# Start-up reordering (weight loads, stacked-weight build, value-buffer clearing, output-projection set-up) and a one-unit shift of the FFN routing schedule

A Trainium2 kernel in raw Bass, reviewed for correctness before it was run.

## The reference

~~~python
import numpy as np
import jax
import jax.numpy as jnp
def _softmax(x, axis=-1):
    return jax.nn.softmax(x, axis=axis)
def _gelu(x):
    return jax.nn.gelu(x, approximate=True)
def _silu(x):
    return jax.nn.silu(x)
def _sigmoid(x):
    return jax.nn.sigmoid(x)
def _layernorm(x, axis=-1, eps=1e-05):
    m = jnp.mean(x, axis=axis, keepdims=True)
    v = jnp.var(x, axis=axis, keepdims=True)
    return (x - m) / jnp.sqrt(v + eps)
def _scatter_add(tgt, idx, src, axis=0):
    return tgt.at[idx].add(src)
def _segment_sum(src, seg, n):
    return jax.ops.segment_sum(src, seg, n)
kernel_name = 'mk_xattn_ffn_d1_seqx_r8_fb1ef3'
def setup_inputs(seed: int=0):
    np.random.seed(seed)
    _w = jnp.asarray
    def _rec_inputs():
        import jax
        import jax.numpy as jnp
        _rk = jax.random.key(seed)
        x = -0.0002928 + 1 * jax.random.normal(jax.random.fold_in(_rk, 1), (16, 128, 128), jnp.float32)
        _lenS = 128 - jax.random.randint(jax.random.fold_in(_rk, 7), (16,), 0, max(1, 128 // 4) + 1, jnp.int32)
        _lenS2 = 128 - jax.random.randint(jax.random.fold_in(_rk, 8), (16,), 0, max(1, 128 // 4) + 1, jnp.int32)
        _ctx_1024P = jax.random.normal(jax.random.fold_in(_rk, 11), (16, 16, 128), jnp.float32)
        _ctx_1024c = jax.random.dirichlet(jax.random.fold_in(_rk, 511), 0.3 * jnp.ones((16,), jnp.float32), (16, 128))
        _ctx_1024t = jnp.einsum('bsk,bkd->bsd', _ctx_1024c, _ctx_1024P)
        _ctx_1024t = _ctx_1024t * jax.lax.rsqrt(jnp.mean(jnp.square(_ctx_1024t)) + 1e-12) * 0.953939
        ctx_1024 = -1.39393e-06 + 0.999914 * (_ctx_1024t + 0.3 * jax.random.normal(jax.random.fold_in(_rk, 611), (16, 128, 128), jnp.float32))
        _validS = jnp.arange(128)[None, :] < _lenS[:, None]
        _validS2 = jnp.arange(128)[None, :] < _lenS2[:, None]
        _causal = jnp.tril(jnp.ones((128, 128), dtype=bool))
        mask_BxS2_if1 = jnp.where(jnp.ones((16, 128), dtype=bool), 1, 0).astype(jnp.int32)
        return (x, ctx_1024, mask_BxS2_if1)
    x, ctx_1024, mask_BxS2_if1 = _rec_inputs()
    def _L0_xattn_setup():
        import jax, jax.numpy as jnp
        import numpy as np
        D_MODEL = 128
        NUM_HEADS = 16
        HEAD_DIM = D_MODEL // NUM_HEADS
        MASK_FUTURE = False
        NEG_INF = -1000000000.0
        def _split_heads(x):
            B, L, _ = x.shape
            return x.reshape(B, L, NUM_HEADS, HEAD_DIM).transpose(0, 2, 1, 3)
        key = jax.random.key(seed)
        ks = jax.random.split(key, 8)
        B, L = (2, 256)
        q = jax.random.normal(ks[0], (B, L, D_MODEL), dtype=jnp.float32)
        k = jax.random.normal(ks[1], (B, L, D_MODEL), dtype=jnp.float32)
        v = jax.random.normal(ks[2], (B, L, D_MODEL), dtype=jnp.float32)
        attention_mask = jnp.ones((B, L), dtype=jnp.int32)
        s = 1.0 / np.sqrt(D_MODEL)
        Wq = jax.random.normal(ks[3], (D_MODEL, D_MODEL), dtype=jnp.float32) * s
        Wk = jax.random.normal(ks[4], (D_MODEL, D_MODEL), dtype=jnp.float32) * s
        Wv = jax.random.normal(ks[5], (D_MODEL, D_MODEL), dtype=jnp.float32) * s
        Wo = jax.random.normal(ks[6], (D_MODEL, D_MODEL), dtype=jnp.float32) * s
        return {'q': q, 'k': k, 'v': v, 'attention_mask': attention_mask, 'Wq': Wq, 'Wk': Wk, 'Wv': Wv, 'Wo': Wo}
    _L0_xattn_all = _L0_xattn_setup()
    _L0_xattn_in = {k: v for k, v in _L0_xattn_all.items() if k in ('Wq', 'Wk', 'Wv', 'Wo')}
    del _L0_xattn_all
    def _L0_ffn_setup():
        import jax, jax.numpy as jnp
        import numpy as np
        TOP_K = 2
        key = jax.random.key(seed)
        k0, k1, k2, k3, k4 = jax.random.split(key, 5)
        B, S, H, I, E = (1, 512, 128, 256, 8)
        hidden_states = jax.random.normal(k0, (B, S, H), dtype=jnp.float32)
        wg = jax.random.normal(k1, (E, H), dtype=jnp.float32) * 0.02
        w1 = jax.random.normal(k2, (E, I, H), dtype=jnp.float32) * 0.02
        w3 = jax.random.normal(k3, (E, I, H), dtype=jnp.float32) * 0.02
        w2 = jax.random.normal(k4, (E, H, I), dtype=jnp.float32) * 0.02
        return {'hidden_states': hidden_states, 'wg': wg, 'w1': w1, 'w3': w3, 'w2': w2}
    _L0_ffn_all = _L0_ffn_setup()
    _L0_ffn_in = {k: v for k, v in _L0_ffn_all.items() if k in ('wg', 'w1', 'w3', 'w2')}
    del _L0_ffn_all
    return {'x': x, 'ctx_1024': ctx_1024, 'mask_BxS2_if1': mask_BxS2_if1, 'L0_xattn_Wq': _L0_xattn_in['Wq'], 'L0_xattn_Wk': _L0_xattn_in['Wk'], 'L0_xattn_Wv': _L0_xattn_in['Wv'], 'L0_xattn_Wo': _L0_xattn_in['Wo'], 'L0_ffn_wg': _L0_ffn_in['wg'], 'L0_ffn_w1': _L0_ffn_in['w1'], 'L0_ffn_w3': _L0_ffn_in['w3'], 'L0_ffn_w2': _L0_ffn_in['w2']}
def reference(x, ctx_1024, mask_BxS2_if1, L0_xattn_Wq, L0_xattn_Wk, L0_xattn_Wv, L0_xattn_Wo, L0_ffn_wg, L0_ffn_w1, L0_ffn_w3, L0_ffn_w2):
    import jax
    import jax.numpy as jnp
    def _L0_xattn_ref(q, k, v, attention_mask, Wq, Wk, Wv, Wo):
        import jax, jax.numpy as jnp
        import numpy as np
        D_MODEL = 128
        NUM_HEADS = 16
        HEAD_DIM = D_MODEL // NUM_HEADS
        MASK_FUTURE = False
        NEG_INF = -1000000000.0
        def _split_heads(x):
            B, L, _ = x.shape
            return x.reshape(B, L, NUM_HEADS, HEAD_DIM).transpose(0, 2, 1, 3)
        B, Lq, _ = q.shape
        Lk = k.shape[1]
        Q = _split_heads(q @ Wq.T)
        K = _split_heads(k @ Wk.T)
        V = _split_heads(v @ Wv.T)
        scale = HEAD_DIM ** 0.5
        scores = jnp.einsum('bhqd,bhkd->bhqk', Q, K) / scale
        mask = (attention_mask == 0)[:, None, None, :]
        scores = jnp.where(mask, NEG_INF, scores)
        if MASK_FUTURE:
            fut = jnp.triu(jnp.ones((Lq, Lk), dtype=bool), k=1)
            scores = jnp.where(fut[None, None], NEG_INF, scores)
        attn = jax.nn.softmax(scores, axis=-1)
        out = jnp.einsum('bhqk,bhkd->bhqd', attn, V)
        out = out.transpose(0, 2, 1, 3).reshape(B, Lq, D_MODEL)
        return out @ Wo.T
    def _L0_ffn_ref(hidden_states, wg, w1, w3, w2):
        import jax, jax.numpy as jnp
        import numpy as np
        TOP_K = 2
        orig_shape = hidden_states.shape
        H = orig_shape[-1]
        E = wg.shape[0]
        x = hidden_states.reshape(-1, H)
        router_logits = x @ wg.T
        probs = jax.nn.softmax(router_logits, axis=-1)
        topk_w, topk_idx = jax.lax.top_k(probs, TOP_K)
        topk_w = topk_w / jnp.sum(topk_w, axis=-1, keepdims=True)
        expert_w = jnp.sum(jax.nn.one_hot(topk_idx, E, dtype=x.dtype) * topk_w[..., None], axis=1)
        h1 = jnp.einsum('th,eih->tei', x, w1)
        h3 = jnp.einsum('th,eih->tei', x, w3)
        y = jnp.einsum('tei,ehi->teh', jax.nn.silu(h1) * h3, w2)
        out = jnp.einsum('te,teh->th', expert_w, y)
        return out.reshape(orig_shape)
    x = x + _L0_xattn_ref(_layernorm(x, axis=-1), ctx_1024, ctx_1024, mask_BxS2_if1, L0_xattn_Wq, L0_xattn_Wk, L0_xattn_Wv, L0_xattn_Wo)
    x = x + _L0_ffn_ref(_layernorm(x, axis=-1), L0_ffn_wg, L0_ffn_w1, L0_ffn_w3, L0_ffn_w2)
    return x
_drawn_inputs = setup_inputs
def setup_inputs(seed=0):
    import zlib
    import numpy as np
    out = dict(_drawn_inputs(seed))
    spreads = {}
    factors = {'L0_ffn_wg': 8.0, 'L0_ffn_w1': 8.0, 'L0_ffn_w3': 8.0, 'L0_ffn_w2': 8.0}
    for name, (base, spread) in spreads.items():
        noise = np.random.default_rng([zlib.crc32(name.encode()), seed]).standard_normal(out[name].shape)
        drawn = base * np.exp(spread * noise) if base else spread * noise
        out[name] = jnp.asarray(drawn.astype(out[name].dtype))
    for name, factor in factors.items():
        out[name] = (out[name] * factor).astype(out[name].dtype)
    return out
~~~

## The kernel before

This version passed the check below.

Parts that the change does not touch are left out, as marked.

~~~python
from contextlib import ExitStack
import numpy as np
import concourse.bass as bass
from concourse import mybir
F32 = mybir.dt.float32
F32R = mybir.dt.float32r
I32 = mybir.dt.int32
ALU = mybir.AluOpType
ACT = mybir.ActivationFunctionType
X = mybir.AxisListType.X
P = 128
B, S, D = 16, 128, 128
H, HD = 16, 8
NG, NJ = 4, 4
R = 32
QB = 4
NQ = B // QB
T = QB * S
E, I = 8, 256
NB = E * I // P
SCALE = float(HD) ** -0.5
NEG = -1.0e9 / SCALE
EPS = 1e-5
LAG = 4
RH = 6
SH = 3
# ... lines 27 to 30 left out
C_ID, C_CQ, C_CK, C_ONE, C_HEAD, C_BATCH, C_EXP, C_LOW, C_BIAS, C_N = 0, 128, 129, 130, 132, 148, 152, 160, 224, 352
# ... lines 32 to 51 left out
WORK_BANKS, STACK_BANKS = (6, 7), (0, 1, 6, 7)
def last_fills(tick):
# ... lines 54 to 62 left out
    if tick == 13:
        fills.append(("ewT", 0))
    return fills
def unit_fills(n):
    q, k = divmod(n, NB)
    fills = []
    if 2 <= q + 1 < NQ and k == 1:
        fills.append(("x2T", q + 1))
    if q + 1 < NQ and k == 3:
        fills.append(("lg", q + 1))
    if q and k == LAG + 2:
        fills.append(("yT", q - 1))
    if q + 1 < NQ and k == 12:
        fills.append(("ewT", q + 1))
    return fills
def slot_order():
    order = ["w", "wo"]
    for u in range(NQ):
        order += [("cT", u), ("xT", u)]
        if u:
            order += [("MT", u - 1)]
        order += [("V", u)] + [("st", u, k) for k in range(2 * NG)]
    order += [("MT", NQ - 1), ("x2T", 0)]
    for tick in range(NG * (QB + 1)):
        order += last_fills(tick)
    for n in range(NQ * NB):
        order += unit_fills(n)
    order += [("yT", NQ - 1)]
    slot, bank_of, turn, used = {}, {}, {}, {}
    alternate = 0
    for n, name in enumerate(order):
        if name[0] == "st" or name[0] == "W" and name[1] < NB // 2:
            bank = STACK_BANKS[name[-1] % 4]
# ... lines 96 to 102 left out
STACKS = [(0, 0), (0, 1), (1, 0), (1, 1), (1, 2), (1, 3), (0, 2), (0, 3)]
NS = len(STACKS)
def program(nc, x, ctx_in, mask, Wq, Wk, Wv, Wo, wg, w1, w3, w2, consts, out):
    slot, bank_of, turn = slot_order()
    with ExitStack() as stack:
        def sb(name, shape, dt=F32):
            return stack.enter_context(nc.sbuf_tensor(name, shape, dt))
        def sem(name):
            return stack.enter_context(nc.semaphore(name))
# ... lines 112 to 166 left out
        def bd_slot(k, n):
            return bd[:, 3 * (1 - k) + n % 3, :].rearrange("p (g j q) -> p g j q", g=NG, j=NJ)
        wt = bd[:, :, :].rearrange("p w (k c) -> p w k c", k=NB)
        w3_lo = st[:, 0, 1, :, :].rearrange("p g (m c) -> p (g m) c", c=P)
        wt_hi = [wt[:, 0], wt[:, 2], wt[:, 4]]
        wt_lo = [wt[:, 1], w3_lo, wt[:, 5]]
        raw = [raw13[:, 0, :], raw13[:, 1, :], ctx_all[:, :, :].rearrange("p b d -> p (b d)")]
        sel_e = nokeep[:, :, :].rearrange("p a (e c) -> p (a e) c", c=P)
        wo_p = ck[:, 0:P]
        y_sb = cT
        o_sb = ck[:, :].rearrange("p (b d) -> p b d", b=QB)
        gt, eq = (keep[:, 0, k * QB * E * E:(k + 1) * QB * E * E].rearrange("p (b e f) -> p b e f", b=QB, e=E) for k in range(2))
        ewT = [x_hi, x_lo]
        flat = st[:, :, :, :, :].rearrange("p a b g t -> p (a b g) t")
        x2_hi = [flat[:, k, :] for k in range(2)]
# ... lines 182 to 189 left out
        bank = [stack.enter_context(nc.psum_tensor(f"bank{k}", [P, 512], F32)) for k in range(8)]
        def work_bank(name):
            return bank[bank_of[name]]
        s1 = [bank[0], bank[1]]
        s2 = [bank[2], bank[3]]
        ob = [bank[4], bank[5]]
        h1 = [bank[0], bank[1]]
        h3 = [bank[2], bank[3]]
        eb, yb = bank[4], bank[5]
        in_c, in_w, in_wg, in_w13, in_w2 = sem("in_c"), sem("in_w"), sem("in_wg"), sem("in_w13"), sem("in_w2")
        in_x = [sem(f"in_x{k}") for k in range(NQ)]
        in_ctx = [sem(f"in_ctx{k}") for k in range(NQ)]
        in_mask = [sem(f"in_mask{k}") for k in range(NQ)]
        out_done = sem("out_done")
        work_full = sem("work_full")
        work_taken = {k: sem(f"work_taken{k}") for k in STACK_BANKS}
        dve_done = sem("dve_done")
        pool_done = sem("pool_done")
        wT_hi_ready = sem("wT_hi_ready")
        wo_p_ready = sem("wo_p_ready")
        ws_ready = sem("ws_ready")
        setup_ready = sem("setup_ready")
        sel_ready = sem("sel_ready")
        mask_ready = sem("mask_ready")
        var_ready = sem("var_ready")
        rstd_ready = sem("rstd_ready")
        xn_ready = sem("xn_ready")
# ... lines 217 to 238 left out
        ysb_ready = sem("ysb_ready")
        def into_sbuf(name):
            return work_taken[bank_of[name]]
        def taken(engine, name):
            engine.wait_ge(into_sbuf(name), turn[name] + 1)
        def stacks_in(engine, u, is_k):
            for k, (kind, _) in enumerate(STACKS):
                if kind == is_k:
                    taken(engine, ("st", u, k))
        def diagonal_in(engine, k, n):
            engine.wait_ge((kbd_ready if k else qbd_ready)[n % 3], 16 * NJ * (n // 3 + 1))
        x_d = x.rearrange("(u b) s d -> u s b d", b=QB)
        ctx_d = ctx_in.rearrange("(u b) s d -> u s b d", b=QB)
        out_d = out.rearrange("(u b) s d -> u s b d", b=QB)
        mask_d = mask.rearrange("(u b) s -> u (b s)", b=QB)
        block = stack.enter_context(nc.Block())
        @block.sync
        def _(sp):
            def load(u):
                sp.dma_start(x_all[:, QB * u:QB * (u + 1), :], x_d[u]).then_inc(in_x[u], 16)
                sp.dma_start(ctx_all[:, QB * u:QB * (u + 1), :], ctx_d[u]).then_inc(in_ctx[u], 16)
            load(0)
            sp.dma_start(cst[:, :], consts).then_inc(in_c, 16)
            for k, w in enumerate((Wq, Wk, Wv, Wo)):
                sp.dma_start(w_nat[:, k, :], w).then_inc(in_w, 16)
            sp.dma_start(wg_nat[0:E, :], wg).then_inc(in_wg, 16)
            for u in range(1, NQ):
                load(u)
            for k, w in enumerate((w1, w3)):
                sp.dma_start(raw[k].rearrange("p (k h) -> p k h", k=NB),
                             w.rearrange("e (c p) h -> p (e c) h", p=P)).then_inc(in_w13, 16)
            def block_diagonal(k, n):
                u, b = divmod(n, QB)
                stacks_in(sp, u, k)
                if n >= 3:
                    sp.wait_ge(s1_full if k else s2_full, NG * (n - 2))
                else:
                    sp.wait_ge(bd_cleared, 3 if k else 6)
                for j in range(NJ):
                    rows = slice(R * j, R * (j + 1))
                    sp.dma_start(bd_slot(k, n)[rows, :, j, :].bitcast(F32), st[rows, u % 2, k, :, b * S:(b + 1) * S].bitcast(F32)
                                 ).then_inc((kbd_ready if k else qbd_ready)[n % 3], 16)
            for u in range(NQ + 1):
                if u == NQ:
                    sp.wait_ge(work_full, slot["cT", NQ - 1] + 1)
                    sp.dma_start(raw[2].rearrange("p (e i) -> p e i", e=E), w2.rearrange("e h i -> h e i")).then_inc(in_w2, 16)
                for b in range(QB):
                    if u < NQ:
# ... lines 287 to 292 left out
            for q in range(NQ):
                taken(sp, ("yT", q))
                sp.dma_start(out_d[q], o_sb).then_inc(out_done, 16)
            sp.wait_ge(out_done, 16 * NQ)
        @block.tensor
        def _(pe):
            def claim(name):
                if turn[name]:
                    pe.wait_ge(into_sbuf(name), turn[name])
                return work_bank(name)
            def split_product(o, w_parts, m_parts, extra=None):
# ... lines 304 to 306 left out
                for k, (w, m) in enumerate(pairs):
                    last = nc.tensor.matmul(o, w, m, start=(k == 0), stop=(k == len(pairs) - 1))
                return last
            def transpose4(name, pieces):
                o = claim(name)
                for k, piece in enumerate(pieces):
                    last = nc.tensor.transpose(o[0:piece.shape[1], P * k:P * k + piece.shape[0]], piece,
                                               ident[0:piece.shape[0], 0:piece.shape[0]])
                last.then_inc(work_full, 1)
            pe.wait_ge(in_c, 16)
            pe.wait_ge(in_w, 64)
            pe.wait_ge(in_wg, 16)
            transpose4("w", [w_nat[:, 0, :], w_nat[:, 1, :], w_nat[:, 2, :], wg_nat[0:E, :]])
            pe.wait_ge(wo_p_ready, 1)
            transpose4("wo", [wo_p])
            def heads_by_query(n):
                pe.wait_ge(oT_ready, n + 1)
                for half in range(2):
                    last = nc.tensor.transpose(ob[n % 2][:, (2 + half) * P:(3 + half) * P], oT[:, n % 2, half * P:(half + 1) * P], ident)
                last.then_inc(oq_full, 1)
            def heads_by_dim(n):
                pe.wait_ge(on_ready, n + 1)
                nc.tensor.transpose(ob[n % 2][:, 0:P], on[:, :], ident).then_inc(on_full, 1)
            def project_out(n):
                pe.wait_ge(onT_ready, n + 1)
                nc.tensor.matmul(ob[n % 2][:, P:2 * P], onT[:, :], wo_s[:, :], start=True, stop=True).then_inc(y_full, 1)
            def fill(name):
                kind, q = name
                if kind == "W":
                    if q < 2:
                        pe.wait_ge(max_done, NG * B)
                    if q == 0:
                        pe.wait_ge(in_w13, 32)
                    if q == NB // 2:
                        pe.wait_ge(in_w2, 16)
                    transpose4(name, [raw[q // 4][:, (4 * (q % 4) + m) * P:(4 * (q % 4) + m + 1) * P] for m in range(4)])
                if kind == "x2T":
                    pe.wait_ge(xn_ready, NQ + q + 1)
                    transpose4(name, [xn[:, b, :] for b in range(QB)])
                if kind == "lg":
                    o = claim(name)
                    taken(pe, ("x2T", q))
                    for b in range(QB):
                        t = slice(b * S, (b + 1) * S)
                        last = split_product(o[:, b * E:(b + 1) * E], (x2_hi[q % 2][:, t], x2_lo[q % 2][:, t]), (wg_hi[:, :], wg_lo[:, :]))
                    last.then_inc(work_full, 1)
                if kind == "ewT":
                    pe.wait_ge(ewp_ready, q + 1)
# ... lines 355 to 358 left out
            def front(u):
                if u < NQ:
                    pe.wait_ge(in_ctx[u], 16)
                    transpose4(("cT", u), [ctx_all[:, QB * u + b, :] for b in range(QB)])
                if u >= 2:
# ... lines 364 to 378 left out
                if u == 0:
                    pe.wait_ge(setup_ready, 1)
                for b in range(QB):
                    last = nc.tensor.matmul(o[:, b * D:(b + 1) * D], cT[:, b * S:(b + 1) * S], wvT[:, :], start=True, stop=True)
                last.then_inc(work_full, 1)
                if u >= 2:
                    project_out(QB * (u - 1) - 1)
                for k, (is_k, g) in enumerate(STACKS):
                    o = claim(("st", u, k))
                    if k < 2 and u:
                        pe.wait_ge(max_done, NG * QB * u)
                    if k == 0:
                        taken(pe, ("xT", u))
                        if u == 0:
                            pe.wait_ge(ws_ready, 1)
                    if is_k and g == 0:
                        pe.wait_ge(cklo_ready, u + 1)
                        pe.wait_ge(mask_ready, u + 1)
                    parts = (ws_hi[:, is_k, g, :], ws_lo[:, is_k, g, :])
                    if is_k:
                        last = split_product(o[:, :], parts, (ck_hi[:, :], ck_lo[:, :]), (bias_w[:, :], nokeep[:, u % 2, :]))
                    else:
                        last = split_product(o[:, :], parts, (x_hi[:, :], x_lo[:, :]))
                    last.then_inc(work_full, 1)
            def values(n, g):
                if g == 0 and n >= 2:
                    pe.wait_ge(x2_done, n - 1)
                if g == 0 and n % QB == 0:
                    taken(pe, ("V", n // QB))
                pe.wait_ge(prob_ready, NG * n + g + 1)
                half, i = g // 2, g % 2
                for j in range(NJ):
                    last = nc.tensor.matmul(ob[n % 2][R * j:R * (j + 1), half * P:(half + 1) * P],
                                            va[(n // QB) % 2][:, ((n % QB) * 4 + half * 2 + i) * NJ + j, :],
                                            prob[n % 2][:, NJ * g + j, :], start=(i == 0), stop=(i == 1),
                                            tile_position=(0, R * j))
                if g == NG - 1:
                    last.then_inc(o_full, 1)
            for u in range(NQ + 1):
                front(u)
# ... lines 419 to 455 left out
            def down(n):
# ... lines 457 to 463 left out
                for c, (w, g) in enumerate(((wt_hi, g_hi), (wt_hi, g_lo), (wt_lo, g_hi))):
                    last = nc.tensor.matmul(yb[:, :], w[2][:, k, :], g[n % RH], start=(k == 0 and c == 0), stop=(k == NB - 1 and c == 2))
                last.then_inc(down_done, 1)
            for k in range(NB // 2 - 4, 3 * NB // 4):
                taken(pe, ("W", k))
# ... lines 469 to 497 left out
        @block.scalar
        def _(act):
            def copy(o, i):
                return nc.scalar.activation(o, i, ACT.Copy)
            def full(name):
                act.wait_ge(work_full, slot[name] + 1)
            full("w")
            wb = work_bank("w")
            copy(w_hi[:, :, :].rearrange("p a d -> p (a d)"), wb[:, 0:2 * D]).then_inc(wT_hi_ready, 1)
            copy(wg_hi[:, :], wb[:, 3 * P:3 * P + E]).then_inc(wT_hi_ready, 1)
            def take_heads(n):
                act.wait_ge(o_full, n + 1)
                if n >= 2:
                    act.wait_ge(oq_full, n - 1)
                copy(oT[:, n % 2, :], ob[n % 2][:, 0:2 * P]).then_inc(oT_ready, 1)
            def take_normalised(n):
                act.wait_ge(on_full, n + 1)
                if n:
                    act.wait_ge(y_full, n)
                copy(onT[:, :], ob[n % 2][:, 0:P]).then_inc(onT_ready, 1)
            def take_weights(k):
                full(("W", k))
                if k == NB // 2:
                    act.wait_ge(s2_full, NG * (B - 2))
                copy(wt_hi[k // 4][:, 4 * (k % 4):4 * (k % 4) + 4, :].rearrange("p k c -> p (k c)"),
                     work_bank(("W", k))[:, :]).then_inc(whi_ready, 1)
            def prepare(q):
                full(("x2T", q))
                if q >= 2:
                    act.wait_ge(h3_full, NB * (q - 1))
                copy(x2_hi[q % 2], work_bank(("x2T", q))[:, :]).then_inc(x2hi_ready, 1)
            def squash(q):
                act.wait_ge(dif_ready, q + 1)
                nc.scalar.activation(th[:, :, :], dif[:, :, :], ACT.Tanh, scale=0.5).then_inc(th_ready, 1)
            for u in range(NQ + 1):
# ... lines 533 to 535 left out
                if u < NQ:
                    full(("cT", u))
                    if u:
                        act.wait_ge(ck_ready, u)
                    copy(cT[:, :], work_bank(("cT", u))[:, :]).then_inc(into_sbuf(("cT", u)), 1)
                    full(("xT", u))
                    copy(x_hi[:, :], work_bank(("xT", u))[:, :]).then_inc(xhi_ready, 1)
                if u >= 2:
                    take_normalised(last_n)
                if u < NQ:
                    full(("V", u))
                    if u >= 2:
                        act.wait_ge(o_full, QB * (u - 1))
                    src = work_bank(("V", u))[:, :].rearrange("p (m i j d) -> p m i j d", i=2, j=NJ, d=HD)
                    dst = va[u % 2].rearrange("p (m i j) r -> p m i j r", i=2, j=NJ)
                    for i in range(2):
                        last = copy(dst[:, :, i, :, HD * i:HD * (i + 1)], src[:, :, i, :, :])
                    last.then_inc(into_sbuf(("V", u)), 1)
                    act.wait_ge(ck_ready, u + 1)
                    copy(ck_hi[:, :], ck[:, :]).then_inc(ckhi_ready, 1)
                    for k, (is_k, g) in enumerate(STACKS):
                        n = NS * u + k
                        full(("st", u, k))
                        if k >= SH:
                            taken(act, ("st", u, k - SH))
# ... lines 561 to 568 left out
                for b in range(QB + 1 if u else 0):
                    for g in range(NG):
# ... lines 571 to 584 left out
                        if b < QB:
                            n = QB * (u - 1) + b
                            k = NG * n + g
                            act.wait_ge(s2_full, k + 1)
                            if g == 0 and n >= 2:
                                act.wait_ge(o_full, n - 1)
                            nc.scalar.activation(prob[n % 2][:, NJ * g:NJ * (g + 1), :].rearrange("p h q -> p (h q)"),
                                                 s2[k % 2][:, :], ACT.Exp, scale=SCALE).then_inc(prob_ready, 1)
            def round_hidden(n):
                act.wait_ge(gg_ready, n + 1)
                if n >= RH:
                    act.wait_ge(down_done, n - RH + 1)
                copy(g_hi[n % RH], gg[n % 3]).then_inc(ghi_ready, 1)
            def take_y(q):
                act.wait_ge(down_done, NB * (q + 1))
                if q:
                    act.wait_ge(work_full, slot["yT", q - 1] + 1)
                copy(y_sb[:, :], yb[:, :]).then_inc(ysb_ready, 1)
            take_weights(3 * NB // 4 - 1)
            take_heads(B - 1)
            for n in range(NQ * NB):
                q, k = divmod(n, NB)
                if k % 2 == 0:
                    m = n // 2
                    act.wait_ge(eb_full, m + 1)
                    if m >= 3:
                        act.wait_ge(silw_ready, 2 * (m - 2))
                    copy(ewb[m % 3], eb[:, :]).then_inc(ewb_ready, 1)
                act.wait_ge(h1_full, n + 1)
                if n >= 3:
                    act.wait_ge(silw_ready, n - 2)
                nc.scalar.activation(sil[n % 3], h1[n % 2][:, :], ACT.Silu).then_inc(sil_ready, 1)
                if n == 2:
                    take_normalised(B - 1)
                if n:
                    round_hidden(n - 1)
                if k == LAG - 1 and q:
                    take_y(q - 1)
                if k == 2 and 2 <= q + 1 < NQ:
                    prepare(q + 1)
                if k == 9 and q + 1 < NQ:
                    squash(q + 1)
            round_hidden(NQ * NB - 1)
            take_y(NQ - 1)
        @block.gpsimd
        def _(pool):
            steps = [0]
            def own(ins):
                steps[0] += 1
                ins.then_inc(pool_done, 1)
                pool.wait_ge(pool_done, steps[0])
            def load_mask(u):
                if u:
                    pool.wait_ge(mask_ready, u)
                pool.dma_start(mask_i[:, :], mask_d[u].partition_broadcast(P)).then_inc(in_mask[u], 16)
            load_mask(0)
            nc.gpsimd.memset(halves[:, :], -0.5)
            nc.gpsimd.memset(ws_hi[:, :, :, :].bitcast(F32), 0.0)
            nc.gpsimd.memset(ws_lo[:, :, :, :].bitcast(F32), 0.0)
            for k in (0, 1, 2):
                nc.gpsimd.memset(bd[:, k, :].bitcast(F32), 0.0).then_inc(bd_cleared, 1)
            def inverse_deviation(m):
                pool.wait_ge(var_ready, m + 1)
                own(nc.gpsimd.tensor_scalar(ve[:, :], mv[:, m, :, 1], EPS, None, ALU.add))
                nc.gpsimd.tensor_tensor(rstd[:, m, :], ve[:, :], halves[:, :], ALU.pow).then_inc(rstd_ready, 1)
            inverse_deviation(0)
            pool.wait_ge(wT_hi_ready, 1)
            taken(pool, "w")
            for k in range(2):
                for src, dst in ((w_hi, ws_hi), (w_lo, ws_lo)):
                    for t in range(3):
                        last = nc.gpsimd.tensor_copy(
                            dst[:, k, :, :].rearrange("p g (j r) -> p (g j) r", j=NJ)[:, :, HD * t:HD * (t + 1)],
                            src[:, k, :].rearrange("p (h d) -> p h d", d=HD))
            last.then_inc(ws_ready, 1)
            for k in (3, 4, 5):
                nc.gpsimd.memset(bd[:, k, :].bitcast(F32), 0.0).then_inc(bd_cleared, 1)
            for u in range(NQ):
                taken(pool, ("cT", u))
                pool.wait_ge(mask_ready, u + 1)
                if u:
                    pool.wait_ge(cklo_ready, u)
                nc.gpsimd.tensor_tensor(ck[:, :], cT[:, :], keep[:, u % 2, :], ALU.mult).then_inc(ck_ready, 1)
                if u + 1 < NQ:
                    load_mask(u + 1)
                    inverse_deviation(u + 1)
            pool.wait_ge(work_full, slot["st", NQ - 1, NS - 1] + 1)
            nc.gpsimd.tensor_copy(sel_e, cst[:, C_EXP:C_EXP + E].unsqueeze(2).to_broadcast([P, E, P])).then_inc(sel_ready, 1)
            inverse_deviation(NQ)
            inverse_deviation(NQ + 1)
            inverse_deviation(NQ + 2)
            for n in range(NQ * NB):
                q, k = divmod(n, NB)
                pool.wait_ge(sil_ready, n + 1)
                pool.wait_ge(ewb_ready, n // 2 + 1)
                if n >= 3:
                    pool.wait_ge(gg_ready, n - 2)
                nc.gpsimd.tensor_tensor(silw[n % 3], sil[n % 3], ewb[(n // 2) % 3], ALU.mult).then_inc(silw_ready, 1)
                if n == 7:
                    inverse_deviation(2 * NQ - 1)
        @block.vector
        def _(dve):
            steps = [0]
            def mark(ins):
                steps[0] += 1
                ins.then_inc(dve_done, 1)
                return steps[0]
            def own(ins):
                dve.wait_ge(dve_done, mark(ins))
            def full(name):
                dve.wait_ge(work_full, slot[name] + 1)
            def statistics(n0, m):
                for b in range(QB):
                    last = mark(nc.vector.bn_stats(stats[:, b, :], x_all[:, n0 + b, :]))
                dve.wait_ge(dve_done, last)
                for b in range(QB):
                    ins = nc.vector.bn_aggr(mv[:, m, b, :], stats[:, b, :])
                    last = mark(ins) if b < QB - 1 else last
                ins.then_inc(var_ready, 1)
            def normalise(n0, m):
                dve.wait_ge(rstd_ready, m + 1)
                for b in range(QB):
                    last = nc.vector.tensor_scalar(xn[:, b, :], x_all[:, n0 + b, :], mv[:, m, b, 0:1], rstd[:, m, b:b + 1],
                                                   ALU.subtract, ALU.mult)
                last.then_inc(xn_ready, 1)
            def masks(u):
                dve.wait_ge(in_mask[u], 16)
                if u >= 2:
                    dve.wait_ge(work_full, slot["st", u - 2, NS - 1] + 1)
                    dve.wait_ge(ck_ready, u - 1)
                own(nc.vector.tensor_scalar(nokeep[:, u % 2, :], mask_i[:, :], 0, None, ALU.is_equal))
                nc.vector.tensor_scalar(keep[:, u % 2, :], nokeep[:, u % 2, :].bitcast(F32), -1.0, 1.0, ALU.mult, ALU.add
                                        ).then_inc(mask_ready, 1)
            nc.vector.memset(ew_p[:, :, :], 0.0)
            for k in range(2):
                own(nc.vector.memset(va[k][:, :, :], 0.0))
            for k in range(2):
                v = va[k].rearrange("p (m i j) r -> p m i j r", i=2, j=NJ)
                own(nc.vector.memset(v[:, :, 0, :, 16:17], 1.0))
                own(nc.vector.memset(v[:, :, 1, :, 17:18], 1.0))
            dve.wait_ge(in_x[0], 16)
            statistics(0, 0)
            dve.wait_ge(in_c, 16)
            dve.wait_ge(in_w, 64)
            for half in range(2):
                cols = slice(half * D // 2, (half + 1) * D // 2)
                last = nc.vector.tensor_copy(wo_p[:, cols].rearrange("p (j i d) -> p j i d", i=2, d=HD),
                                             w_nat[:, 3, cols].rearrange("p (i j d) -> p j i d", i=2, d=HD))
            last.then_inc(wo_p_ready, 1)
            normalise(0, 0)
            full("w")
            wb = work_bank("w")
            dve.wait_ge(wT_hi_ready, 2)
            nc.vector.tensor_copy(wvT[:, :], wb[:, 2 * P:3 * P])
            nc.vector.tensor_tensor(wg_lo[:, :], wb[:, 3 * P:3 * P + E], wg_hi[:, :].bitcast(F32), ALU.subtract)
            nc.vector.tensor_tensor(w_lo[:, :, :].rearrange("p a d -> p (a d)"), wb[:, 0:2 * D],
                                    w_hi[:, :, :].rearrange("p a d -> p (a d)").bitcast(F32), ALU.subtract).then_inc(into_sbuf("w"), 1)
            full("wo")
            nc.vector.tensor_copy(wo_s[:, :], work_bank("wo")[:, 0:D]).then_inc(into_sbuf("wo"), 1)
            nc.vector.tensor_copy(bias_w[:, :], cst[:, C_BIAS:C_BIAS + P])
            nc.vector.tensor_copy(ones_b[:, :, :], cst[:, C_BATCH:C_BATCH + QB].unsqueeze(2).to_broadcast([P, QB, P])
                                  ).then_inc(setup_ready, 1)
            masks(0)
            def take_projection(n):
                dve.wait_ge(y_full, n + 1)
                nc.vector.tensor_tensor(x_all[:, n, :], ob[n % 2][:, P:2 * P], x_all[:, n, :], ALU.add).then_inc(x2_done, 1)
            def normalise_heads(n):
                dve.wait_ge(oq_full, n + 1)
                heads = ob[n % 2][:, 2 * P:4 * P].rearrange("p (m r) -> p m r", r=R)
                own(nc.vector.reciprocal(rz[:, :].rearrange("p (m i) -> p m i", i=2), heads[:, :, 16:18]))
                if n:
                    dve.wait_ge(on_full, n)
# ... lines 757 to 767 left out
            def split_x2(q):
# ... lines 769 to 772 left out
                nc.vector.tensor_tensor(x2_lo[q % 2], work_bank(("x2T", q))[:, :], x2_hi[q % 2].bitcast(F32),
                                        ALU.subtract).then_inc(into_sbuf(("x2T", q)), 1)
            def routing_step(q, k):
                other = lg[:, :, :].unsqueeze(2).to_broadcast([P, QB, E, E])
                this = lg[:, :, :].unsqueeze(3).to_broadcast([P, QB, E, E])
                lower = cst[:, C_LOW:C_LOW + E * E].rearrange("p (e f) -> p e f", e=E)
                if k == 0:
                    full(("lg", q))
                    nc.vector.tensor_copy(lg[:, :, :].rearrange("p b e -> p (b e)"),
                                          work_bank(("lg", q))[:, 0:QB * E]).then_inc(into_sbuf(("lg", q)), 1)
                    taken(dve, ("lg", q))
                if k < 2:
                    for b in (2 * k, 2 * k + 1):
                        own(nc.vector.tensor_tensor(eq[:, b], other[:, b], this[:, b], ALU.is_equal))
                        nc.vector.tensor_tensor(gt[:, b], other[:, b], this[:, b], ALU.is_gt)
                        last = mark(nc.vector.tensor_tensor(eq[:, b], eq[:, b], lower, ALU.mult))
                    dve.wait_ge(dve_done, last)
                if k == 2:
                    own(nc.vector.tensor_tensor(gt, gt, eq, ALU.add))
# ... lines 792 to 807 left out
            def take_weights(q):
                full(("ewT", q))
                if q >= 2:
                    dve.wait_ge(eb_full, E * (q - 1))
                nc.vector.tensor_copy(ewT[q % 2][:, :], work_bank(("ewT", q))[:, :]).then_inc(into_sbuf(("ewT", q)), 1)
            def finish(q):
                full(("yT", q))
                if q:
                    dve.wait_ge(out_done, 16 * q)
                nc.vector.tensor_tensor(o_sb.rearrange("p b d -> p (b d)"), work_bank(("yT", q))[:, :],
                                        x_all[:, QB * q:QB * (q + 1), :].rearrange("p b d -> p (b d)"),
                                        ALU.add).then_inc(into_sbuf(("yT", q)), 1)
            def rest_of_weights(k):
                full(("W", k))
# ... lines 822 to 825 left out
                nc.vector.tensor_tensor(wt_lo[k // 4][:, piece, :].rearrange("p k c -> p (k c)"), work_bank(("W", k))[:, :],
                                        wt_hi[k // 4][:, piece, :].rearrange("p k c -> p (k c)").bitcast(F32),
                                        ALU.subtract).then_inc(into_sbuf(("W", k)), 1)
            for u in range(NQ + 1):
                if u >= 2:
                    normalise_heads(QB * (u - 1) - 1)
                if u < NQ:
# ... lines 833 to 836 left out
                    nc.vector.tensor_tensor(x_lo[:, :], work_bank(("xT", u))[:, :], x_hi[:, :].bitcast(F32),
                                            ALU.subtract).then_inc(into_sbuf(("xT", u)), 1)
                if u >= 1:
                    full(("MT", u - 1))
                    if u >= 2:
                        dve.wait_ge(s2_full, NG * QB * (u - 1))
                    mt = work_bank(("MT", u - 1))[:, 0:P]
                    nc.vector.tensor_tensor(m_bd[:, :, :], mt.unsqueeze(1).to_broadcast([P, H, P]),
                                            cst[:, C_HEAD:C_HEAD + H].unsqueeze(2).to_broadcast([P, H, P]),
                                            ALU.mult).then_inc(into_sbuf(("MT", u - 1)), 1)
                if u >= 2:
                    take_projection(QB * (u - 1) - 1)
                if u == NQ:
                    split_x2(0)
                if u < NQ:
                    dve.wait_ge(ckhi_ready, u + 1)
                    nc.vector.tensor_tensor(ck_lo[:, :], ck[:, :], ck_hi[:, :].bitcast(F32), ALU.subtract).then_inc(cklo_ready, 1)
                    if u >= 2:
                        dve.wait_ge(s1_full, NG * QB * (u - 1))
                        dve.wait_ge(s2_full, NG * QB * (u - 1))
                        for n in range(QB * (u - 1) - 3, QB * (u - 1)):
                            diagonal_in(dve, 1, n)
                            diagonal_in(dve, 0, n)
                    for k, (is_k, g) in enumerate(STACKS):
                        n = NS * u + k
                        full(("st", u, k))
                        dve.wait_ge(sthi_ready, n + 1)
                        nc.vector.scalar_tensor_tensor(
                            st[:, u % 2, is_k, g, :], st_hi[:, n % SH, :].bitcast(F32),
                            cst[:, (C_CK if is_k else C_CQ):(C_CK if is_k else C_CQ) + 1],
                            work_bank(("st", u, k))[:, :], ALU.mult, ALU.add).then_inc(into_sbuf(("st", u, k)), 1)
                for b in range(QB + 1):
                    for g in range(NG):
                        if u >= 1 and b >= 2 and g == 1:
                            normalise_heads(QB * (u - 1) + b - 2)
                        if u >= 1 and b >= 2 and g == 3:
                            take_projection(QB * (u - 1) + b - 2)
                        if u == NQ:
# ... lines 875 to 899 left out
                    if u + 1 < NQ:
                        if b == 1:
                            dve.wait_ge(in_x[u + 1], 16)
                            statistics(QB * (u + 1), u + 1)
                        if b == 2:
# ... lines 905 to 920 left out
            for n in range(NQ * NB):
# ... lines 922 to 931 left out
                if n:
                    hidden_rest(n - 1)
                if k == LAG + 3 and q:
                    finish(q - 1)
                if n == 6:
                    second_statistics(NQ - 1)
                if 2 <= q + 1 < NQ:
                    if k == 0:
                        normalise(QB * (q + 1), NQ + q + 1)
                    if k == 2:
                        split_x2(q + 1)
                if q + 1 < NQ:
                    if 4 <= k < 8:
                        routing_step(q + 1, k - 4)
                    if k in (9, 10):
                        routing_step(q + 1, k - 5)
                    if k == 12:
                        take_weights(q + 1)
            hidden_rest(NQ * NB - 1)
            finish(NQ - 1)
_INS = ["x", "ctx_1024", "mask_BxS2_if1", "L0_xattn_Wq", "L0_xattn_Wk", "L0_xattn_Wv", "L0_xattn_Wo", "L0_ffn_wg",
        "L0_ffn_w1", "L0_ffn_w3", "L0_ffn_w2"]
def kernel(**inputs):
# ... lines 955 to 959 left out
    args = [nc.dram_tensor(name, a.shape, mybir.dt.from_np(a.dtype), kind="ExternalInput").ap() for name, a in arrays.items()]
    out = nc.dram_tensor("out", (B, S, D), F32, kind="ExternalOutput").ap()
# ... lines 962 to 964 left out
~~~

## The change

The change shortens the start of the kernel. Loads are split between the SP and ACT queues, and the output-projection weight is fetched under its own semaphore and transposed only after the first unit's stacks. The tripled query/key weights are built by two broadcast copies on ScalarE and VectorE instead of twelve GpSimd copies, and clearing of `va[1]`, `ew_p` and half of `bd` moves off the critical path. In the FFN loop the router chain runs one unit later, and the layer-norm of the next token block is written two units earlier.

~~~diff
--- before.py
+++ after.py
@@ -67,22 +67,24 @@
     q, k = divmod(n, NB)
     fills = []
     if 2 <= q + 1 < NQ and k == 1:
         fills.append(("x2T", q + 1))
-    if q + 1 < NQ and k == 3:
+    if q + 1 < NQ and k == 4:
         fills.append(("lg", q + 1))
     if q and k == LAG + 2:
         fills.append(("yT", q - 1))
-    if q + 1 < NQ and k == 12:
+    if q + 1 < NQ and k == 13:
         fills.append(("ewT", q + 1))
     return fills
 def slot_order():
-    order = ["w", "wo"]
+    order = ["w"]
     for u in range(NQ):
         order += [("cT", u), ("xT", u)]
         if u:
             order += [("MT", u - 1)]
         order += [("V", u)] + [("st", u, k) for k in range(2 * NG)]
+        if u == 0:
+            order += ["wo"]
     order += [("MT", NQ - 1), ("x2T", 0)]
     for tick in range(NG * (QB + 1)):
         order += last_fills(tick)
     for n in range(NQ * NB):
@@ -171,9 +173,9 @@
         wt_hi = [wt[:, 0], wt[:, 2], wt[:, 4]]
         wt_lo = [wt[:, 1], w3_lo, wt[:, 5]]
         raw = [raw13[:, 0, :], raw13[:, 1, :], ctx_all[:, :, :].rearrange("p b d -> p (b d)")]
         sel_e = nokeep[:, :, :].rearrange("p a (e c) -> p (a e) c", c=P)
-        wo_p = ck[:, 0:P]
+        wo_p = on
         y_sb = cT
         o_sb = ck[:, :].rearrange("p (b d) -> p b d", b=QB)
         gt, eq = (keep[:, 0, k * QB * E * E:(k + 1) * QB * E * E].rearrange("p (b e f) -> p b e f", b=QB, e=E) for k in range(2))
         ewT = [x_hi, x_lo]
@@ -195,9 +197,9 @@
         ob = [bank[4], bank[5]]
         h1 = [bank[0], bank[1]]
         h3 = [bank[2], bank[3]]
         eb, yb = bank[4], bank[5]
-        in_c, in_w, in_wg, in_w13, in_w2 = sem("in_c"), sem("in_w"), sem("in_wg"), sem("in_w13"), sem("in_w2")
+        in_c, in_w, in_wo, in_wg, in_w13, in_w2 = sem("in_c"), sem("in_w"), sem("in_wo"), sem("in_wg"), sem("in_w13"), sem("in_w2")
         in_x = [sem(f"in_x{k}") for k in range(NQ)]
         in_ctx = [sem(f"in_ctx{k}") for k in range(NQ)]
         in_mask = [sem(f"in_mask{k}") for k in range(NQ)]
         out_done = sem("out_done")
@@ -206,9 +208,10 @@
         dve_done = sem("dve_done")
         pool_done = sem("pool_done")
         wT_hi_ready = sem("wT_hi_ready")
         wo_p_ready = sem("wo_p_ready")
-        ws_ready = sem("ws_ready")
+        ws_cleared, ws_ready = sem("ws_cleared"), sem("ws_ready")
+        va_cleared = sem("va_cleared")
         setup_ready = sem("setup_ready")
         sel_ready = sem("sel_ready")
         mask_ready = sem("mask_ready")
         var_ready = sem("var_ready")
@@ -250,19 +253,23 @@
         x_d = x.rearrange("(u b) s d -> u s b d", b=QB)
         ctx_d = ctx_in.rearrange("(u b) s d -> u s b d", b=QB)
         out_d = out.rearrange("(u b) s d -> u s b d", b=QB)
         mask_d = mask.rearrange("(u b) s -> u (b s)", b=QB)
+        def stack_columns(ws):
+            heads = ws[:, :, :, :].rearrange("p k g (j r) -> p (k g j) r", j=NJ)
+            return heads[:, :, 0:3 * HD].rearrange("p h (t d) -> p h t d", t=3)
+        def three_times(w):
+            return w[:, :, :].rearrange("p k (h d) -> p (k h) d", d=HD).unsqueeze(2).to_broadcast([P, 2 * H, 3, HD])
         block = stack.enter_context(nc.Block())
         @block.sync
         def _(sp):
             def load(u):
                 sp.dma_start(x_all[:, QB * u:QB * (u + 1), :], x_d[u]).then_inc(in_x[u], 16)
                 sp.dma_start(ctx_all[:, QB * u:QB * (u + 1), :], ctx_d[u]).then_inc(in_ctx[u], 16)
-            load(0)
-            sp.dma_start(cst[:, :], consts).then_inc(in_c, 16)
-            for k, w in enumerate((Wq, Wk, Wv, Wo)):
+            sp.dma_start(x_all[:, 0:QB, :], x_d[0]).then_inc(in_x[0], 16)
+            for k, w in enumerate((Wq, Wk, Wv)):
                 sp.dma_start(w_nat[:, k, :], w).then_inc(in_w, 16)
-            sp.dma_start(wg_nat[0:E, :], wg).then_inc(in_wg, 16)
+            sp.wait_ge(in_ctx[0], 16)
             for u in range(1, NQ):
                 load(u)
             for k, w in enumerate((w1, w3)):
                 sp.dma_start(raw[k].rearrange("p (k h) -> p k h", k=NB),
@@ -313,13 +320,11 @@
                     last = nc.tensor.transpose(o[0:piece.shape[1], P * k:P * k + piece.shape[0]], piece,
                                                ident[0:piece.shape[0], 0:piece.shape[0]])
                 last.then_inc(work_full, 1)
             pe.wait_ge(in_c, 16)
-            pe.wait_ge(in_w, 64)
+            pe.wait_ge(in_w, 48)
             pe.wait_ge(in_wg, 16)
             transpose4("w", [w_nat[:, 0, :], w_nat[:, 1, :], w_nat[:, 2, :], wg_nat[0:E, :]])
-            pe.wait_ge(wo_p_ready, 1)
-            transpose4("wo", [wo_p])
             def heads_by_query(n):
                 pe.wait_ge(oT_ready, n + 1)
                 for half in range(2):
                     last = nc.tensor.transpose(ob[n % 2][:, (2 + half) * P:(3 + half) * P], oT[:, n % 2, half * P:(half + 1) * P], ident)
@@ -389,18 +394,23 @@
                         pe.wait_ge(max_done, NG * QB * u)
                     if k == 0:
                         taken(pe, ("xT", u))
                         if u == 0:
-                            pe.wait_ge(ws_ready, 1)
+                            pe.wait_ge(ws_ready, 2)
                     if is_k and g == 0:
                         pe.wait_ge(cklo_ready, u + 1)
                         pe.wait_ge(mask_ready, u + 1)
+                        if u == 0:
+                            pe.wait_ge(setup_ready, 2)
                     parts = (ws_hi[:, is_k, g, :], ws_lo[:, is_k, g, :])
                     if is_k:
                         last = split_product(o[:, :], parts, (ck_hi[:, :], ck_lo[:, :]), (bias_w[:, :], nokeep[:, u % 2, :]))
                     else:
                         last = split_product(o[:, :], parts, (x_hi[:, :], x_lo[:, :]))
                     last.then_inc(work_full, 1)
+                if u == 0:
+                    pe.wait_ge(wo_p_ready, 1)
+                    transpose4("wo", [wo_p[:, :]])
             def values(n, g):
                 if g == 0 and n >= 2:
                     pe.wait_ge(x2_done, n - 1)
                 if g == 0 and n % QB == 0:
@@ -500,12 +510,19 @@
             def copy(o, i):
                 return nc.scalar.activation(o, i, ACT.Copy)
             def full(name):
                 act.wait_ge(work_full, slot[name] + 1)
+            act.dma_start(cst[:, :], consts).then_inc(in_c, 16)
+            act.dma_start(wg_nat[0:E, :], wg).then_inc(in_wg, 16)
+            act.dma_start(ctx_all[:, 0:QB, :], ctx_d[0]).then_inc(in_ctx[0], 16)
+            act.dma_start(w_nat[:, 3, :], Wo).then_inc(in_wo, 16)
             full("w")
             wb = work_bank("w")
             copy(w_hi[:, :, :].rearrange("p a d -> p (a d)"), wb[:, 0:2 * D]).then_inc(wT_hi_ready, 1)
             copy(wg_hi[:, :], wb[:, 3 * P:3 * P + E]).then_inc(wT_hi_ready, 1)
+            act.wait_ge(wT_hi_ready, 2)
+            act.wait_ge(ws_cleared, 1)
+            copy(stack_columns(ws_hi), three_times(w_hi)).then_inc(ws_ready, 1)
             def take_heads(n):
                 act.wait_ge(o_full, n + 1)
                 if n >= 2:
                     act.wait_ge(oq_full, n - 1)
@@ -547,8 +564,10 @@
                     if u >= 2:
                         act.wait_ge(o_full, QB * (u - 1))
                     src = work_bank(("V", u))[:, :].rearrange("p (m i j d) -> p m i j d", i=2, j=NJ, d=HD)
                     dst = va[u % 2].rearrange("p (m i j) r -> p m i j r", i=2, j=NJ)
+                    if u < 2:
+                        act.wait_ge(va_cleared, u + 1)
                     for i in range(2):
                         last = copy(dst[:, :, i, :, HD * i:HD * (i + 1)], src[:, :, i, :, :])
                     last.then_inc(into_sbuf(("V", u)), 1)
                     act.wait_ge(ck_ready, u + 1)
@@ -621,9 +640,9 @@
                 if k == LAG - 1 and q:
                     take_y(q - 1)
                 if k == 2 and 2 <= q + 1 < NQ:
                     prepare(q + 1)
-                if k == 9 and q + 1 < NQ:
+                if k == 10 and q + 1 < NQ:
                     squash(q + 1)
             round_hidden(NQ * NB - 1)
             take_y(NQ - 1)
         @block.gpsimd
@@ -639,33 +658,25 @@
                 pool.dma_start(mask_i[:, :], mask_d[u].partition_broadcast(P)).then_inc(in_mask[u], 16)
             load_mask(0)
             nc.gpsimd.memset(halves[:, :], -0.5)
             nc.gpsimd.memset(ws_hi[:, :, :, :].bitcast(F32), 0.0)
-            nc.gpsimd.memset(ws_lo[:, :, :, :].bitcast(F32), 0.0)
-            for k in (0, 1, 2):
-                nc.gpsimd.memset(bd[:, k, :].bitcast(F32), 0.0).then_inc(bd_cleared, 1)
+            nc.gpsimd.memset(ws_lo[:, :, :, :].bitcast(F32), 0.0).then_inc(ws_cleared, 1)
             def inverse_deviation(m):
                 pool.wait_ge(var_ready, m + 1)
                 own(nc.gpsimd.tensor_scalar(ve[:, :], mv[:, m, :, 1], EPS, None, ALU.add))
                 nc.gpsimd.tensor_tensor(rstd[:, m, :], ve[:, :], halves[:, :], ALU.pow).then_inc(rstd_ready, 1)
             inverse_deviation(0)
-            pool.wait_ge(wT_hi_ready, 1)
-            taken(pool, "w")
-            for k in range(2):
-                for src, dst in ((w_hi, ws_hi), (w_lo, ws_lo)):
-                    for t in range(3):
-                        last = nc.gpsimd.tensor_copy(
-                            dst[:, k, :, :].rearrange("p g (j r) -> p (g j) r", j=NJ)[:, :, HD * t:HD * (t + 1)],
-                            src[:, k, :].rearrange("p (h d) -> p h d", d=HD))
-            last.then_inc(ws_ready, 1)
-            for k in (3, 4, 5):
+            for k in (0, 1, 2):
                 nc.gpsimd.memset(bd[:, k, :].bitcast(F32), 0.0).then_inc(bd_cleared, 1)
             for u in range(NQ):
                 taken(pool, ("cT", u))
                 pool.wait_ge(mask_ready, u + 1)
                 if u:
                     pool.wait_ge(cklo_ready, u)
                 nc.gpsimd.tensor_tensor(ck[:, :], cT[:, :], keep[:, u % 2, :], ALU.mult).then_inc(ck_ready, 1)
+                if u == 0:
+                    for k in (3, 4, 5):
+                        nc.gpsimd.memset(bd[:, k, :].bitcast(F32), 0.0).then_inc(bd_cleared, 1)
                 if u + 1 < NQ:
                     load_mask(u + 1)
                     inverse_deviation(u + 1)
             pool.wait_ge(work_full, slot["st", NQ - 1, NS - 1] + 1)
@@ -714,38 +725,31 @@
                     dve.wait_ge(ck_ready, u - 1)
                 own(nc.vector.tensor_scalar(nokeep[:, u % 2, :], mask_i[:, :], 0, None, ALU.is_equal))
                 nc.vector.tensor_scalar(keep[:, u % 2, :], nokeep[:, u % 2, :].bitcast(F32), -1.0, 1.0, ALU.mult, ALU.add
                                         ).then_inc(mask_ready, 1)
-            nc.vector.memset(ew_p[:, :, :], 0.0)
-            for k in range(2):
+            def clear_values(k):
                 own(nc.vector.memset(va[k][:, :, :], 0.0))
-            for k in range(2):
                 v = va[k].rearrange("p (m i j) r -> p m i j r", i=2, j=NJ)
-                own(nc.vector.memset(v[:, :, 0, :, 16:17], 1.0))
-                own(nc.vector.memset(v[:, :, 1, :, 17:18], 1.0))
+                nc.vector.memset(v[:, :, 0, :, 16:17], 1.0)
+                nc.vector.memset(v[:, :, 1, :, 17:18], 1.0).then_inc(va_cleared, 1)
+            clear_values(0)
             dve.wait_ge(in_x[0], 16)
             statistics(0, 0)
-            dve.wait_ge(in_c, 16)
-            dve.wait_ge(in_w, 64)
-            for half in range(2):
-                cols = slice(half * D // 2, (half + 1) * D // 2)
-                last = nc.vector.tensor_copy(wo_p[:, cols].rearrange("p (j i d) -> p j i d", i=2, d=HD),
-                                             w_nat[:, 3, cols].rearrange("p (i j d) -> p j i d", i=2, d=HD))
-            last.then_inc(wo_p_ready, 1)
-            normalise(0, 0)
             full("w")
             wb = work_bank("w")
             dve.wait_ge(wT_hi_ready, 2)
-            nc.vector.tensor_copy(wvT[:, :], wb[:, 2 * P:3 * P])
+            nc.vector.tensor_copy(wvT[:, :], wb[:, 2 * P:3 * P]).then_inc(setup_ready, 1)
             nc.vector.tensor_tensor(wg_lo[:, :], wb[:, 3 * P:3 * P + E], wg_hi[:, :].bitcast(F32), ALU.subtract)
             nc.vector.tensor_tensor(w_lo[:, :, :].rearrange("p a d -> p (a d)"), wb[:, 0:2 * D],
                                     w_hi[:, :, :].rearrange("p a d -> p (a d)").bitcast(F32), ALU.subtract).then_inc(into_sbuf("w"), 1)
-            full("wo")
-            nc.vector.tensor_copy(wo_s[:, :], work_bank("wo")[:, 0:D]).then_inc(into_sbuf("wo"), 1)
+            normalise(0, 0)
+            taken(dve, "w")
+            dve.wait_ge(ws_cleared, 1)
+            nc.vector.tensor_copy(stack_columns(ws_lo), three_times(w_lo)).then_inc(ws_ready, 1)
+            masks(0)
             nc.vector.tensor_copy(bias_w[:, :], cst[:, C_BIAS:C_BIAS + P])
             nc.vector.tensor_copy(ones_b[:, :, :], cst[:, C_BATCH:C_BATCH + QB].unsqueeze(2).to_broadcast([P, QB, P])
                                   ).then_inc(setup_ready, 1)
-            masks(0)
             def take_projection(n):
                 dve.wait_ge(y_full, n + 1)
                 nc.vector.tensor_tensor(x_all[:, n, :], ob[n % 2][:, P:2 * P], x_all[:, n, :], ALU.add).then_inc(x2_done, 1)
             def normalise_heads(n):
@@ -847,8 +851,15 @@
                 if u >= 2:
                     take_projection(QB * (u - 1) - 1)
                 if u == NQ:
                     split_x2(0)
+                if u == 0:
+                    dve.wait_ge(in_wo, 16)
+                    for half in range(2):
+                        cols = slice(half * D // 2, (half + 1) * D // 2)
+                        last = nc.vector.tensor_copy(wo_p[:, cols].rearrange("p (j i d) -> p j i d", i=2, d=HD),
+                                                     w_nat[:, 3, cols].rearrange("p (i j d) -> p j i d", i=2, d=HD))
+                    last.then_inc(wo_p_ready, 1)
                 if u < NQ:
                     dve.wait_ge(ckhi_ready, u + 1)
                     nc.vector.tensor_tensor(ck_lo[:, :], ck[:, :], ck_hi[:, :].bitcast(F32), ALU.subtract).then_inc(cklo_ready, 1)
                     if u >= 2:
@@ -864,8 +875,13 @@
                         nc.vector.scalar_tensor_tensor(
                             st[:, u % 2, is_k, g, :], st_hi[:, n % SH, :].bitcast(F32),
                             cst[:, (C_CK if is_k else C_CQ):(C_CK if is_k else C_CQ) + 1],
                             work_bank(("st", u, k))[:, :], ALU.mult, ALU.add).then_inc(into_sbuf(("st", u, k)), 1)
+                if u == 0:
+                    full("wo")
+                    nc.vector.tensor_copy(wo_s[:, :], work_bank("wo")[:, 0:D]).then_inc(into_sbuf("wo"), 1)
+                    nc.vector.memset(ew_p[:, :, :], 0.0)
+                    clear_values(1)
                 for b in range(QB + 1):
                     for g in range(NG):
                         if u >= 1 and b >= 2 and g == 1:
                             normalise_heads(QB * (u - 1) + b - 2)
@@ -935,18 +951,18 @@
                     finish(q - 1)
                 if n == 6:
                     second_statistics(NQ - 1)
                 if 2 <= q + 1 < NQ:
-                    if k == 0:
-                        normalise(QB * (q + 1), NQ + q + 1)
                     if k == 2:
                         split_x2(q + 1)
+                if q + 2 < NQ and k == 14:
+                    normalise(QB * (q + 2), NQ + q + 2)
                 if q + 1 < NQ:
-                    if 4 <= k < 8:
-                        routing_step(q + 1, k - 4)
-                    if k in (9, 10):
+                    if 5 <= k < 9:
                         routing_step(q + 1, k - 5)
-                    if k == 12:
+                    if k in (10, 11):
+                        routing_step(q + 1, k - 6)
+                    if k == 13:
                         take_weights(q + 1)
             hidden_rest(NQ * NB - 1)
             finish(NQ - 1)
 _INS = ["x", "ctx_1024", "mask_BxS2_if1", "L0_xattn_Wq", "L0_xattn_Wk", "L0_xattn_Wv", "L0_xattn_Wo", "L0_ffn_wg",
~~~

## The check

The check is the build for the chip, then a run in the instruction-level simulator with its race detector on. The run must end, and the outputs must be finite and agree with the reference within bounds. The ways it can end:

A. it passes
B. a data race: two accesses to the same memory (SBUF, PSUM or DRAM) that nothing orders, a PSUM bank conflict among them
C. a semaphore race: a wait that different increments can meet, or an increment or clear that is not ordered with a wait and can change what the wait sees
D. deadlock or hang: instructions wait on each other for ever, whether the build finds the cycle, the simulator stops, or the run times out
E. NaN or inf turns up in an output or on the way
F. wrong values: finite, but they differ from the reference by more than the check allows
G. a read of memory that was never written or still holds another tile's data, or an access out of bounds
H. the build refuses the kernel: no space, an operand or instruction that the hardware rules do not allow, or a check of the builder such as low-precision accumulation
I. the chip stops the program with an error

## The review, before the run

**Moved "wo" slot (PSUM).** `slot_order` puts "wo" after the eight stacks of u = 0. PE issues `transpose4("wo", ...)` at the end of that stack loop, so `work_full` numbering still matches issue order. If the non-stack names alternate between the two work banks, they run w→6, cT→7, xT→6, V→7, wo→6, and cT1 lands on 7. "wo" then has turn 4 on bank 6, after w, xT, st2 and st6. DVE takes st6 before it reaches `full("wo")`, and it writes `wo_p` before any stack, so no cycle forms.

**`wo_p = on`.** DVE writes both halves (all 128 columns) after `in_wo`, and PE waits `wo_p_ready`. DVE passes `full("wo")` long before `normalise_heads(0)` overwrites `on`. `wo_s` reaches `project_out(0)` through on_ready, on_full and onT_ready. The old overlap with `ck` is gone, so the Pool write of `ck` has no reader to respect.

**Input loads.** `in_w` now has three DMAs, and PE waits 48. `in_wo`, `in_c`, `in_wg` and `in_ctx[0]` each have one DMA of 16. DVE no longer waits `in_c`, but its first read of `cst` (`bias_w`) follows `full("w")`, which PE signals only after `in_c`. That transitive order suffices, and Pool's later read of `cst` already relied on it.

**Stacked weights.** `stack_columns` gives [128, 32, 3, 8]: (k g j) = 32 and 24 of 32 columns. `three_times` gives the same shape from (k h) = 32, with h = (g j) as in the old copies.
- Both copies wait `ws_cleared`, which is on the second memset, so the first memset is covered too.
- ACT waits `wT_hi_ready` 2 for its own `w_hi`. DVE waits `taken(dve, "w")` for its own `w_lo`.
- PE waits `ws_ready` 2, one increment from each engine, so neither alone can satisfy it.
- Source and destination dtypes match, as in the Pool copies that passed. Three free dimensions are already used by the ACT `V` copy.

**`setup_ready`.** Value 1 covers `wvT` before V. Value 2 covers `bias_w` and `ones_b`, and PE waits for it before the first key stack. Both increments come from DVE in order.

**`va`.** The zero memset is waited by `own`. The ones columns 16 and 17 are disjoint, and `va_cleared` is on the last. ACT waits u + 1 for u < 2. `clear_values(1)` precedes DVE's u = 1 and depends only on u = 0 work. `ew_p` is zeroed long before routing.

**`bd_cleared`.** There are still six increments in order, three for K and six for Q. The later three follow `ck(0)`, which needs nothing from the diagonals.

**FFN shift.** lg moves to k = 4, routing steps 0–3 to k = 5–8, squash to 10, steps 4–5 to 10–11, and ewT with its take to 13. Every producer-to-consumer gap inside the chain is unchanged. Work order around yT (k = 6) is unchanged, so the turns still match. DVE at n = 10 waits for ACT's squash in that unit; ACT needs `gg_ready` 10 first, which DVE raised at n = 9. ewT is taken at k = 13, ahead of the next block's first unit.

**`normalise` at k = 14.** With q = 0 and 1 it handles blocks 2 and 3, the same set as before. `rstd_ready` 7 comes before Pool's unit loop, and 8 comes at n = 7. The previous `xn` reader, x2T(1), finished before lg(1). x2T(2) at n = 17 is confirmed by `split_x2(2)` at n = 18, before the rewrite at n = 30.

**Least trusted place.** `w_nat[:, 3, :]` is now read after `x_lo` has been written. If `w_nat` shares storage with an early working buffer in the allocation lines not shown, that read would be spoiled. Nothing shown suggests it does.

Chances: A 86%, B 5%, C 1%, D 2%, E 1%, F 2%, G 1%, H 2%, I 0%.

Forecast: A.

## The result

The version passed the check.

## Which parts matter

Each of these was run through the same check:

- the change without its part at lines 504 to 645 (from `full("w")`) of the kernel before: deadlocked ("DeadlockException: Deadlock detected! / simulate(): machine quiescent with 15 timeline(s) still parked — deadlock: /   core 0 I-2498: parked on SemWait { wait: SyncWait { sync_type: semaphore, id: 119, ant_name: Some("work_full"), wait_mode: sem_ge_imm, wait_value: Some(1), wait_reg: None }, receive_overhead_ns: 8 }")

## Why

**The loads and the one part that was run without.** The version passed, so the orderings it uses held under the race detector. One other run is shown, without the edits at lines 504 to 645. Those are all of ACT's edits and Pool's edit that puts `ws_cleared` on the `ws_lo` memset and drops the first three `bd` clears there. It deadlocked on `work_full` at 1.
- SP no longer issues the loads of `cst`, `wg` and `Wo`, nor the first context block. The added ACT lines, such as `act.dma_start(cst[:, :], consts).then_inc(in_c, 16)`, are now their only source.
- On PE, `pe.wait_ge(in_c, 16)` stands before `transpose4("w", ...)`, which raises `work_full` to 1.
- On ACT without its part, `full("w")` comes first. On DVE, `full("w")` follows `statistics(0, 0)`. Both wait for 1, because "w" is first in `slot_order`. The message does not name the parked engine.
- So ACT and DVE wait for PE, and PE waits for a load nobody issues. This is a missing producer and not a cycle. SP's new `sp.wait_ge(in_ctx[0], 16)` loses its producer in the same way. So does DVE's wait on `ws_cleared`, which stands after its `full("w")`.

In the full change the four ACT loads stand before ACT's first wait, so no semaphore wait on ACT can hold them back.

**The place of "wo".** `slot_order` now lists it after the eight stacks of u = 0, and PE issues it there. DVE writes `wo_p` before the stacks and reaches `full("wo")` after them. Had DVE kept `full("wo")` at its old place, it would stand before the `ws_lo` copy. PE's `pe.wait_ge(ws_ready, 2)` stands before its "wo" transpose. DVE would then wait for PE and PE for DVE (not run). Had only the PE call moved and not the list entry, every `full` between the two places would wait for a count one too high (not run).

**Stacked weights.** ACT fills `ws_hi` and DVE fills `ws_lo`, each adding 1 to `ws_ready`. PE waits for 2, so it needs both. With the old value 1, this wait by itself would ask for only one of the two copies (not run). Both copies wait for `ws_cleared`, which sits on the second of Pool's two memsets of `ws_hi` and `ws_lo`, so neither can be wiped afterwards.

**`setup_ready`.** It now counts two DVE steps. Value 1 covers `wvT` for the V products. Value 2 covers `bias_w`, and PE asks for it before the first key stack. The old wait for 1 alone would no longer cover `bias_w` (not run).

**`va`.** ACT's `act.wait_ge(va_cleared, u + 1)` orders the clearing directly before ACT's V copy, now that `clear_values(1)` runs after the first stacks. For u = 1 it may be redundant: DVE's `statistics(QB * (u + 1), u + 1)` for that block follows `clear_values(1)`, and the block's "xT", which needs them, comes before its "V" in `slot_order` (not run without the wait).

**FFN schedule.** `lg`, the routing steps, `squash`, `ewT` and its take all move by one unit, so their mutual gaps stay and the order around `yT` is the same. `normalise` moves two units earlier, to n = 14 and n = 30. It needs `rstd_ready` 7 and 8. Pool raises seven before its FFN loop and the eighth at n = 7. Before the second rewrite of `xn`, DVE has passed `split_x2(2)` at n = 18, which uses the result of the transpose that reads `xn` (its waits are in lines left out).

**What is not settled.** The failing run stopped at the start. It does not show whether the `va_cleared` wait, the ACT copy of `ws_hi`, Pool's `ws_cleared` increment or the move of `squash` is needed on its own. No run isolates the "wo" move or the FFN shift. Storage for `w_nat`, the PE unit loop and parts of the routing are left out above, so the pass is the evidence there.

## On a chip

`va_cleared` is raised only by the last of several DVE memsets, and the DVE perf-modes page of the Trainium skill says the flush between DVE operations is not a data-visibility fence, so the simulator pass leaves open whether the earlier column of ones has always landed on the chip. Nothing shown measures whether the new load order saves time there.

## The review in hindsight

The forecast A was right. It was decided by counting each new or changed semaphore against its waits: `in_w` at 48 for three loads, `ws_ready` at 2 with one increment from each of two engines, and `setup_ready` at 1 and 2. Tracing "wo" through slot order, PE order and DVE order ("it writes `wo_p` before any stack, so no cycle forms") ruled out a deadlock there.

There is one real gap. Under "Input loads" the review counted increments but did not say that the issuer had changed to ACT, and it did not mention the new `sp.wait_ge(in_ctx[0], 16)`. SP now depends on ACT having issued its loads. The closing line is that the four `act.dma_start` calls precede ACT's `full("w")`. The run without lines 504 to 645 of the change stopped on `work_full` at 1, which by the code follows from these missing loads.

The place it trusted least, the later read of `w_nat[:, 3, :]`, caused no failure. The allocation lines are left out above, so the doubt was fair.

## What to carry to other kernels

When loads move from one engine's queue to another, check for each load semaphore that some engine still issues the load, and that the issue stands before that engine's first wait that depends on it. The run without the ACT loads, which left out other edits too, ended in deadlock: by the code, PE's first transposes never start and the engines that wait for them park. A deadlock report naming a wait on `work_full` may show only a victim, so follow the producer back to its own first wait.
